# A change to a kernel

A Trainium2 kernel in raw Bass. Each change is traced through the code before it is run; then its result is given, and at the end why.

## The inputs

The reference program's inputs, by name, type and shape:

~~~text
L0_attn_x: float32 [8, 1024, 256]
L0_attn_W_dt: float32 [256, 256]
L0_attn_b_dt: float32 [256]
L0_attn_W_B: float32 [8, 256]
L0_attn_W_C: float32 [8, 256]
L0_attn_A_log: float32 [256, 8]
L0_attn_D_param: float32 [256]
L0_ffn_gate_w: float32 [15, 256]
L0_ffn_fc1_w: float32 [15, 512, 256]
L0_ffn_fc1_b: float32 [15, 512]
L0_ffn_geglu_mult: float32 [15, 256]
L0_ffn_fc2_w: float32 [15, 256, 256]
L0_ffn_fc2_b: float32 [15, 256]
L0_ffn_s_fc1_w: float32 [1024, 256]
L0_ffn_s_fc1_b: float32 [1024]
L0_ffn_s_geglu_mult: float32 [512]
L0_ffn_s_fc2_w: float32 [256, 512]
L0_ffn_s_fc2_b: float32 [256]
~~~

## The kernel

This version passes the check below. Parts that the changes do not touch are left out, as marked.

~~~python
from contextlib import ExitStack
import concourse.bass as bass
from concourse import mybir
F32 = mybir.dt.float32
I32 = mybir.dt.int32
U32 = mybir.dt.uint32
BF16 = mybir.dt.bfloat16
ALU = mybir.AluOpType
ACT = mybir.ActivationFunctionType
AX = mybir.AxisListType
ds = bass.ds
P = 128
EPS = 1e-5
DT_MID, DT_HALF = (0.1 + 0.001) / 2.0, (0.1 - 0.001) / 2.0
SHARP = 0.5
# ... lines 16 to 25 left out
def model_kernel(nc, x, W_dt_t, b_dt, W_bc_t, A_log, D_param, gate_t, fc1_t, fc1_b, mult_t, fc2_t,
                 fc2_b, s_fc1_t, s_fc1_b, s_mult, s_fc2_t, s_fc2_b, out):
    NB, T, D = x.shape
    N = A_log.shape[1]
# ... lines 30 to 32 left out
    TILES = TOK // P
# ... lines 34 to 55 left out
    with ExitStack() as ctx:
        def sb(name, shape, dt=F32):
            return ctx.enter_context(nc.sbuf_tensor(name, shape, dt))
        phase_sems = []
        phase_no = [0]
        def sem(name):
            phase_sems.append(nc.alloc_semaphore(f"{name}_of{phase_no[0]}"))
            return phase_sems[-1]
# ... lines 64 to 67 left out
        def wait(eng, signal, count):
            if not isinstance(count, int) or count > 0:
                eng.wait_ge(signal, count)
# ... lines 71 to 93 left out
        bank = ctx.enter_context(nc.psum_tensor("bank", [P, 8, 512], F32))
# ... lines 95 to 111 left out
        with ExitStack() as part:
            def sb(name, shape, dt=F32):
                return part.enter_context(nc.sbuf_tensor(name, shape, dt))
            a_neg = sb("a_neg", [P, KD, N])
            c_tok = sb("c_tok", [P, TILES, N])
# ... lines 117 to 120 left out
            def first_stage(order, held):
# ... lines 122 to 127 left out
                def sb(name, shape, dt=F32):
                    return weights_part.enter_context(nc.sbuf_tensor(f"{name}_in{held}", shape, dt))
# ... lines 130 to 135 left out
                def sb(name, shape, dt=F32):
                    return load_part.enter_context(nc.sbuf_tensor(f"{name}_in{held}", shape, dt))
# ... lines 138 to 148 left out
                parked = sems("parked")
# ... lines 150 to 161 left out
                with nc.Block() as block:
# ... lines 163 to 203 left out
                    def _(pool):
# ... lines 205 to 216 left out
                        def rstds(g, s):
# ... lines 218 to 220 left out
                            pool.tensor_scalar(rstd[s][:], meanvar[s][:, :, 1], EPS, None, ALU.add).then_inc(eps_added, 1)
# ... lines 222 to 229 left out
                        def add_skip(g, c):
                            pool.wait_ge(dx_made, g + 1)
                            pool.tensor_tensor(xin[c][:], xin[c][:], dx[c % 2][:], ALU.add).then_inc(skip_made, 1)
                        def add_log(j, s):
# ... lines 234 to 237 left out
                            pool.tensor_tensor(dt_j, dt_j, mag[s][:], ALU.add).then_inc(sp_made, 1)
# ... lines 239 to 253 left out
                    def _(dve):
# ... lines 255 to 272 left out
                        def positive(j, s):
# ... lines 274 to 277 left out
                            for e in range(KD):
                                last = dve.tensor_scalar(dts[:, e, kept_at(j)], bank[:, 2 * s + e, :], bdt[:, e:e + 1],
                                                         0.0, ALU.add, ALU.max)
                            last.then_inc(pos_made, 1)
                        def keep_c(j):
                            dve.wait_ge(c_turned, j + 1)
                            dve.tensor_copy(c_tok[:, ds(order[j] * GT, GT), :],
# ... lines 285 to 351 left out
                    def _(act):
                        act.wait_ge(c_loaded, 80)
                        act.activation(a_neg[:], a_neg[:], ACT.Tanh, scale=SHARP / (A_HALF + 1e-8)).then_inc(c_a, 1)
                        act.wait_ge(c_a, 1)
                        act.activation(a_neg[:], a_neg[:], ACT.Exp, scale=A_HALF / SHARP).then_inc(c_a, 1)
# ... lines 357 to 360 left out
                        def normalise(g, c):
# ... lines 362 to 366 left out
                            for i in range(GT):
                                last = act.activation(xn[s][:, i, :], xin[c][:, i, :], ACT.Identity, bias=off[s][:, i:i + 1],
                                                      scale=rstd[s][:, i:i + 1])
                            last.then_inc(xn_made, 1)
                        def copy_xT(g):
                            act.wait_ge(xn_turned, g + 1)
                            if g >= 2 * held:
                                act.wait_ge(parked[g % 2], 32 * ((g - 2 * held) // 2 + 1))
                            act.activation(xs[:, :, kept_at(g)], bank[:, 5:7, :], ACT.Copy).then_inc(xT_written, 1)
                        def logs(j, s):
                            act.wait_ge(projected, j + 1)
                            wait(act, c_turned, j - 3)
                            wait(act, bc_sent[j % 4], 16 * (j // 4))
                            act.activation(bc[j % 4][:], bank[0:2 * N, 4, :], ACT.Copy).then_inc(bc_kept, 1)
                            act.wait_ge(pos_made, j + 1)
                            wait(act, sp_made, j - 1)
                            settle(act)
                            for e in range(KD):
                                last = act.activation(mag[s][:, e, :], bank[:, 2 * s + e, :], ACT.Abs, bias=bdt[:, e:e + 1])
                            last.then_inc(mag_made, 1)
                            act.wait_ge(mag_made, j + 1)
                            act.activation(mag[s][:], mag[s][:], ACT.Exp, scale=-1.0).then_inc(e_made, 1)
                            act.wait_ge(e_made, j + 1)
                            act.activation(mag[s][:], mag[s][:], ACT.Ln, bias=one_col[:, 0:1]).then_inc(l_made, 1)
                        normalise(0, 0)
                        def step(it, c, g):
                            if g + 1 < GROUPS:
                                normalise(g + 1, (g + 1) % 4)
                            copy_xT(g)
                            if g > 1:
                                logs(g - 2, c % 2)
                        for g in range(GROUPS):
                            step(g // 4, g % 4, g)
                        logs(GROUPS - 2, 0)
                        logs(GROUPS - 1, 1)
                load_part.close()
                end_phase()
                weights_part.close()
            first_stage(list(range(2 * KEEP, GROUPS)) + list(range(2 * KEEP)), KEEP)
            held = KEEP * T
            gT4 = arena_x[:, 0:KD * held].rearrange("p (k b t) -> p k b t", k=KD, b=KEEP)
            dtT4 = arena_dt[:, 0:KD * held].rearrange("p (k b t) -> p k b t", k=KD, b=KEEP)
            fast_part = ExitStack()
            def sb(name, shape, dt=F32):
                return fast_part.enter_context(nc.sbuf_tensor(name, shape, dt))
            TB = T // P
            TH = T // 2
            STATES = 3
            state = [sb(f"state{s}", [P, KD, T]) for s in range(STATES)]
            BUFS = 3
            b_all = [sb(f"b_all{s}", [P, T]) for s in range(BUFS)]
# ... lines 418 to 423 stand in the diff
            sbx = sb("sbx", [P, 2 * KS])
            stats = sb("stats2", [P, GT, 6])
            meanvar = [sb(f"meanvar2_{s}", [P, GT, 2]) for s in range(2)]
            rstd = [sb(f"rstd2_{s}", [P, GT]) for s in range(2)]
            minus_mean = sb("minus_mean2", [P, GT])
            off = [sb(f"off2_{s}", [P, GT]) for s in range(2)]
            free_x, free_dt = [KD * held], [KD * held]
            def in_arena(arena, free, words):
                at = free[0]
                free[0] += words
                assert free[0] <= KD * TOK
                return arena[:, at:at + words]
            tanh_z = in_arena(arena_x, free_x, KD * T).rearrange("p (k t) -> p k t", k=KD)
            xnT = [in_arena(arena_x, free_x, KD * GN).rearrange("p (k t) -> p k t", k=KD) for _ in range(2)]
            xn2 = [in_arena(arena_x, free_x, GT * D).rearrange("p (i d) -> p i d", i=GT) for _ in range(2)]
            y_acc.append(in_arena(arena_dt, free_dt, TB * D).rearrange("p (t d) -> p t d", t=TB))
            sw1 = in_arena(arena_dt, free_dt, KD * 2 * FS).rearrange("p (k f) -> p k f", k=KD)
            HIDS = 3
            hid = [in_arena(arena_dt, free_dt, 2 * GN).rearrange("p (h t) -> p h t", h=2) for _ in range(HIDS)]
            assert free_dt[0] <= LOGITS_AT
            def decay(k):
# ... lines 445 to 450 stand in the diff
            b_loaded = sems("b_loaded", BUFS)
# ... lines 452 to 457 stand in the diff
            batch_loaded = sems("batch_loaded", 2)
            s_loaded, pads_made = sem("s_loaded"), sem("pads_made")
            st_made, ag_made, ep_made, mean_turned, rs_made, off_made = [sem(n) for n in (
                "st_made", "ag_made", "ep_made", "mean_turned", "rs_made", "off_made")]
            xn2_made, xn2_turned, xnT_made, logits_done, logits_kept = [sem(n) for n in (
                "xn2_made", "xn2_turned", "xnT_made", "logits_done", "logits_kept")]
            gate_done, x_done, gate_kept, x_kept = [sem(n) for n in ("gate_done", "x_done", "gate_kept", "x_kept")]
            xn2_stored, hid_stored = sems("xn2_stored"), sems("hid_stored", HIDS)
            UNITS = NB * N
            EARLY_SLOTS = EARLY * KS
            MEASURED, ROOTED, NORMALISED, TURNED, COPIED, FIRST_SLOT = 10, 12, 11, 11, 12, 12
            def group_at(j, after):
                g = (j - after) // KS
                return [g] if (j - after) % KS == 0 and 0 <= g < EARLY else []
            def slot_at(j):
                q = j - FIRST_SLOT
                return [q] if 0 <= q < EARLY_SLOTS else []
            with nc.Block() as block:
                @block.scalar
                def _(act):
                    act.preload_act_table_set("exp_and_others")
                    def clamp_dt(b):
                        if b >= KEEP:
                            act.wait_ge(batch_loaded[b % 2], 32 * ((b - KEEP) // 2 + 1))
                        dt_b = dtT4[:, :, b % KEEP, :]
                        act.activation(dt_b, dt_b, ACT.Tanh, bias=tanh_bias[:, 0:1],
                                       scale=SHARP / (DT_HALF + 1e-8)).then_inc(dt_tanh, 1)
                    def make_dt(b):
                        act.wait_ge(dt_tanh, b + 1)
                        dt_b = dtT4[:, :, b % KEEP, :]
                        act.activation(dt_b, dt_b, ACT.Identity, bias=dt_mid[:, 0:1],
                                       scale=DT_HALF / SHARP).then_inc(dt_made, 1)
                    def tanhs(j):
                        b, n = j // N, j % N
                        if n == 0:
                            act.wait_ge(dt_made, b + 1)
                        wait(act, decay_made, 2 * j)
                        for k in range(KD):
                            last = act.activation(tanh_z[:, k, :], dtT4[:, k, b % KEEP, :], ACT.Tanh, scale=a_neg[:, k, n:n + 1])
                        last.then_inc(tanh_made, 1)
                    def exps(j, k):
# ... lines 499 to 504 stand in the diff
                        if n == 0:
                            wait(act, sq_summed, b - 1)
                            onto = sq[b % 2]
                        else:
                            before_last = (j - 2) // N * (N - 1) + (j - 2) % N
                            wait(act, sq_made, before_last)
                            onto = sq_one[j % 2]
                        act.activation(onto[:], state[j % STATES][:, :, 0:T:SEG], ACT.Square).then_inc(sq_taken, 1)
                    def keep_gate(q):
                        act.wait_ge(gate_done, q + 1)
                        wait(act, hid_stored[q % HIDS], 16 * (q // HIDS))
                        act.activation(hid[q % HIDS][:, 0, :], bank[:, FC, :], ACT.Copy).then_inc(gate_kept, 1)
                    def keep_x(q):
                        i = q % KS
                        act.wait_ge(x_done, q + 1)
                        act.activation(hid[q % HIDS][:, 1, :], bank[:, FC, :], ACT.Identity, bias=sbx[:, i:i + 1])\
                           .then_inc(x_kept, 1)
                    def copy_xnT(g, k):
                        act.wait_ge(xn2_turned, KD * g + k + 1)
                        if k == 0:
                            wait(act, x_done, KS * (g - 1))
                            wait(act, logits_done, g - 1)
                        act.activation(xnT[g % 2][:, k, :], bank[:, SHARED, :], ACT.Copy).then_inc(xnT_made, 1)
                    clamp_dt(0)
                    make_dt(0)
                    tanhs(0)
                    exps(0, 0)
                    exps(0, 1)
                    for j in range(UNITS):
                        b, n = j // N, j % N
                        for q in slot_at(j - 2):
                            keep_x(q)
                        if j + 1 < UNITS:
                            tanhs(j + 1)
                            exps(j + 1, 0)
                        for g in group_at(j, COPIED):
# ... lines 541 to 546 stand in the diff
                        for g in group_at(j, COPIED):
                            copy_xnT(g, 1)
                        if n == 3 and b + 1 < NB:
                            clamp_dt(b + 1)
                        if n == 4 and b + 1 < NB:
                            make_dt(b + 1)
                    for q in slot_at(UNITS - 2):
# ... lines 554 to 559 stand in the diff
                    pool.memset(all_logits, -3.0e38).then_inc(pads_made, 1)
                    def times_dt(b, k):
                        pool.wait_ge(dt_made, b + 1)
                        g_b = gT4[:, k, b % KEEP, :]
                        pool.tensor_tensor(g_b, g_b, dtT4[:, k, b % KEEP, :], ALU.mult).then_inc(g_made, 1)
                    def add_square(j):
                        b, n = j // N, j % N
                        pool.wait_ge(sq_taken, j + 1)
                        if n > 0:
                            wait(pool, sq_made, b * (N - 1) + n - 1)
                            pool.tensor_tensor(sq[b % 2][:], sq[b % 2][:], sq_one[j % 2][:], ALU.add).then_inc(sq_made, 1)
                    def rstds(g):
                        c = g % 2
                        pool.wait_ge(ag_made, g + 1)
                        wait(pool, xn2_made, g - 1)
                        pool.tensor_scalar(rstd[c][:], meanvar[c][:, :, 1], EPS, None, ALU.add).then_inc(ep_made, 1)
                        pool.wait_ge(ep_made, g + 1)
                        pool.tensor_scalar(minus_mean[:], meanvar[c][:, :, 0], -1.0, None, ALU.mult).then_inc(mean_turned, 1)
                        pool.tensor_tensor(rstd[c][:], rstd[c][:], minus_half[:].to_broadcast([P, GT]), ALU.pow)\
                            .then_inc(rs_made, 1)
                        pool.wait_ge(mean_turned, g + 1)
                        pool.wait_ge(rs_made, g + 1)
                        pool.tensor_tensor(off[c][:], minus_mean[:], rstd[c][:], ALU.mult).then_inc(off_made, 1)
                    def normalise(g):
                        pool.wait_ge(off_made, g + 1)
                        wait(pool, xn2_turned, KD * (g - 1))
                        wait(pool, xn2_stored[g % 2], 16 * (g // 2))
                        for i in range(GT):
# ... lines 588 to 593 stand in the diff
                        for hf in range(2):
                            here = slice(hf * TH, (hf + 1) * TH)
                            pool.wait_ge(b_loaded[j % BUFS], 16 * (j // BUFS + 1))
                            wait(pool, turned, BY_PE * (j - STATES) + (2 if hf == 0 else BY_PE))
                            wait(pool, sq_taken, j - STATES + 1)
                            if n == 0 and hf == 0:
                                pool.wait_ge(g_made, KD * (b + 1))
                            pool.tensor_tensor(
                                state[j % STATES][:, :, here], gT4[:, :, b % KEEP, here],
                                b_all[j % BUFS][:, here].unsqueeze(1).to_broadcast([P, KD, TH]), ALU.mult).then_inc(u_made, 1)
                        if j > 1:
# ... lines 605 to 620 stand in the diff
                                    bank[:, TURN + (BY_PE * j + q) % 2, i * D + k * P:i * D + (k + 1) * P],
                                    state[j % STATES][:, k, t // GT * CH + t % GT:(t // GT + 1) * CH:GT], ident[:])
                        last.then_inc(turned, 1)
                    def add_squares(b):
                        pe.wait_ge(sq_made, (N - 1) * (b + 1))
                        wait(pe, norms_checked, b)
                        wait(pe, xnT_made, KD * min(EARLY, 2 * b))
                        wait(pe, logits_kept, min(EARLY, 2 * b - 1))
                        for k in range(KD):
                            last = pe.matmul(norms_in_psum, ones[:], sq[b % 2][:, k, :], start=(k == 0), stop=(k == KD - 1))
                        last.then_inc(sq_summed, 1)
                    def fc1(q, h):
                        g, i = q // KS, q % KS
                        if h == 0:
                            pe.wait_ge(xnT_made, KD * (g + 1))
                            wait(pe, x_kept, q)
                        else:
                            pe.wait_ge(gate_kept, q + 1)
                        for k in range(KD):
                            last = pe.matmul(bank[:, FC, :], sw1[:, k, (FS, 0)[h] + i * P:(FS, 0)[h] + (i + 1) * P],
                                             xnT[g % 2][:, k, :], start=(k == 0), stop=(k == KD - 1))
                        last.then_inc((gate_done, x_done)[h], 1)
                    def logits(g):
                        wait(pe, norms_checked, (KS * g + FIRST_SLOT + 1) // N)
                        for i in range(GT):
                            for k in range(KD):
                                last = pe.matmul(bank[:, SHARED, i * (E + 1):i * (E + 1) + E], xnT[g % 2][:, k, i * P:(i + 1) * P],
                                                 sgate[:, k, :], start=(k == 0), stop=(k == KD - 1))
                        last.then_inc(logits_done, 1)
                    def turn_xn2(g, k):
                        pe.wait_ge(xn2_made, g + 1)
                        wait(pe, xnT_made, KD * g + k)
                        wait(pe, logits_kept, g)
                        wait(pe, norms_checked, (KS * g + TURNED) // N)
                        for i in range(GT):
                            last = pe.transpose(bank[:, SHARED, i * P:(i + 1) * P], xn2[g % 2][:, i, k * P:(k + 1) * P], ident[:])
                        last.then_inc(xn2_turned, 1)
                    pe.wait_ge(s_loaded, 48)
                    for j in range(UNITS):
                        turn(j, 0)
                        turn(j, 1)
                        if j > 0 and j % N == 0:
                            add_squares(j // N - 1)
                        for q in slot_at(j):
                            fc1(q, 0)
                        for g in group_at(j, TURNED):
                            turn_xn2(g, 0)
                        turn(j, 2)
                        turn(j, 3)
                        for g in group_at(j, TURNED):
                            turn_xn2(g, 1)
                        for q in slot_at(j):
                            fc1(q, 1)
                            if q % KS == 1:
                                logits(q // KS)
                    add_squares(NB - 1)
                @block.vector
                def _(dve):
                    dve.memset(in_bounds[:], 1.0).then_inc(bounds_clear, 1)
                    dve.wait_ge(bounds_clear, 1)
                    def check(b):
                        dve.wait_ge(sq_summed, b + 1)
                        dve.scalar_tensor_tensor(in_bounds[:], norms_in_psum, NORM2_SURE,
                                                 in_bounds[:], ALU.is_le, ALU.min).then_inc(norms_checked, 1)
                        dve.wait_ge(norms_checked, b + 1)
                    dve.wait_ge(dt_made, 1)
                    dve.tensor_tensor(gT4[:, 0, 0, :], gT4[:, 0, 0, :], dtT4[:, 0, 0, :], ALU.mult).then_inc(g_made, 1)
                    def scan(j, k):
                        dve.wait_ge(decay_made, 2 * j + k + 1)
                        dve.wait_ge(u_made, 2 * (j + 1))
                        h = state[j % STATES][:, k, :]
                        dve.tensor_tensor_scan(h, decay(k), h, 0.0, ALU.mult, ALU.add).then_inc(scanned, 1)
                    def add_y(j, q):
                        b, n = j // N, j % N
# ... lines 695 to 701 stand in the diff
                                c_tok[:, b * TB + t, n:n + 1], y_acc[b % ACCS][:, t, :], ALU.mult, ALU.add)
# ... lines 703 to 709 stand in the diff
                        wait(dve, off_made, g - 1)
                        for i in range(GT):
                            last = dve.bn_aggr(meanvar[g % 2][:, i, :], stats[:, i, :])
                        last.then_inc(ag_made, 1)
                    def keep_logits(g):
                        dve.wait_ge(logits_done, g + 1)
                        dve.wait_ge(pads_made, 1)
                        dve.tensor_copy(all_logits[:, g * GT:(g + 1) * GT, 0:E],
                                        bank[:, SHARED, 0:GT * (E + 1)].rearrange("p (i e) -> p i e", e=E + 1)[:, :, 0:E])\
                           .then_inc(logits_kept, 1)
                    for j in range(UNITS):
                        b, n = j // N, j % N
                        scan(j, 0)
                        if j > 0:
                            add_y(j - 1, 0)
                            add_y(j - 1, 1)
# ... lines 726 to 739 stand in the diff
                            keep_logits(g)
                    check(NB - 1)
                    dve.tensor_reduce(all_in[:], in_bounds[:], AX.X, ALU.min).then_inc(checked, 1)
                    dve.wait_ge(checked, 1)
                    dve.tensor_scalar(out_of_bounds[:], all_in[:], 0.5, None, ALU.is_lt).then_inc(checked, 1)
                    dve.wait_ge(checked, 2)
                @block.sync
                def _(sp):
                    def rows_of(t, b):
                        return t[b * T:(b + 1) * T, :].rearrange("(h p i) d -> p h i d", p=P, i=GT)
                    def halves(buf):
                        return buf[:].rearrange("p (h i) d -> p h i d", i=GT)
                    def load(b):
                        c = b % ACCS
                        wait(sp, acc_stored[c], 16 * (b // ACCS))
                        if b >= ACCS:
# ... lines 756 to 762 stand in the diff
                        wait(sp, u_made, 2 * (j - BUFS + 1))
                        sp.dma_start(b_all[j % BUFS][:], bc_rows[n, b * T:(b + 1) * T].partition_broadcast(P))\
                          .then_inc(b_loaded[j % BUFS], 16)
                    def load_batch(b):
                        c = b % KEEP
                        sp.wait_ge(scanned, 2 * N * (b - KEEP + 1))
                        wait(sp, batch_loaded[b % 2], 32 * ((b - KEEP) // 2))
                        sp.dma_start(gT4[:, :, c, :], x_parked[:, :, c * T:(c + 1) * T]).then_inc(batch_loaded[b % 2], 16)
                        sp.dma_start(dtT4[:, :, c, :], dt_parked[:, :, c * T:(c + 1) * T]).then_inc(batch_loaded[b % 2], 16)
                    def store_xn2(g):
                        sp.wait_ge(xn2_made, g + 1)
                        sp.dma_start(group_rows(x_norm, g), xn2[g % 2]).then_inc(xn2_stored[g % 2], 16)
                    def store_hid(q):
                        sp.wait_ge(gate_kept, q + 1)
                        sp.wait_ge(x_kept, q + 1)
                        sp.dma_start(hid_rows[q], hid[q % HIDS]).then_inc(hid_stored[q % HIDS], 16)
                    for j in range(BUFS):
                        load_b(j)
                    load(0)
                    load(1)
                    load(2)
                    sp.dma_start(sgate[:], gate_t.rearrange("(k p) e -> p k e", p=P)).then_inc(s_loaded, 16)
                    sp.dma_start(sw1, s_fc1_t.rearrange("(k p) f -> p k f", p=P)).then_inc(s_loaded, 16)
                    with nc.allow_non_contiguous_dma(reason="small constants, once"):
                        sp.dma_start(sbx[:], s_fc1_b.rearrange("(k p) -> p k", p=P)).then_inc(s_loaded, 16)
                    LATER = 5
                    for j in range(BUFS, UNITS + FIRST_SLOT + 2 + LATER + KS):
                        if j < UNITS:
                            load_b(j)
                        if j % N == 1 + LATER and N < j <= N * NB + 1 + LATER:
                            store(j // N - 1)
                        if j % N == LATER and j > N and j // N - 1 + KEEP < NB:
                            load_batch(j // N - 1 + KEEP)
                        if j >= 2 * N and (j - 2 * N) % N == LATER and j // N - 2 + ACCS < NB:
                            load(j // N - 2 + ACCS)
                        for g in group_at(j - LATER, NORMALISED + 1):
                            store_xn2(g)
                        for q in slot_at(j - LATER - 1):
                            store_hid(q)
                    for c in range(ACCS):
                        sp.wait_ge(acc_stored[c], 16 * len(range(c, NB, ACCS)))
                    for c in range(2):
                        sp.wait_ge(xn2_stored[c], 16 * len(range(c, EARLY, 2)))
                    for c in range(HIDS):
                        sp.wait_ge(hid_stored[c], 16 * len(range(c, EARLY_SLOTS, HIDS)))
            fast_part.close()
            end_phase()
            rescaled = nc.values_load(out_of_bounds[0:1, 0:1], min_val=0, max_val=1)
            with nc.If(rescaled > 0):
# ... lines 812 to 816 left out
                with nc.Block() as block:
                    @block.scalar
                    def _(act):
                        act.preload_act_table_set("exp_and_others")
                        for b in range(NB):
                            dt_b = dtT4[:, :, b, :]
                            act.activation(dt_b, dt_b, ACT.Tanh, bias=tanh_bias[:, 0:1],
                                           scale=SHARP / (DT_HALF + 1e-8)).then_inc(whole_tanh, 1)
                            act.wait_ge(whole_tanh, b + 1)
                            act.activation(dt_b, dt_b, ACT.Identity, bias=dt_mid[:, 0:1],
                                           scale=DT_HALF / SHARP).then_inc(whole_dt, 1)
# ... lines 828 to 835 left out
                def sb(name, shape, dt=F32):
                    return scan_part.enter_context(nc.sbuf_tensor(name, shape, dt))
# ... lines 838 to 848 left out
                scale = sb("scale", [P, NB])
# ... lines 850 to 867 left out
                with nc.Block() as block:
# ... lines 869 to 892 left out
                    def _(act):
                        act.preload_act_table_set("exp_and_others")
                        def body(it, s, seg, L):
# ... lines 896 to 899 left out
                            act.activation(z, z, ACT.Exp, scale=DA_HALF / SHARP).then_inc(dA_made[s], 1)
# ... lines 901 to 927 left out
                    def _(dve):
# ... lines 929 to 932 left out
                        def body(it, s, seg, L):
# ... lines 934 to 953 left out
                            dve.tensor_tensor(grid(h0), grid(t1), u3[:, :, :, 0], ALU.add).then_inc(h0_made, 1)
# ... lines 955 to 958 left out
                            dve.tensor_reduce(norm2[:], bank[:, 4, 0:W].rearrange("p (r b) -> p b r", r=R), AX.X,
                                              ALU.add).then_inc(norm2_made, 1)
                            dve.wait_ge(norm_made, seg + 1)
                            dve.tensor_scalar(norm[:], norm[:], 1e-8, None, ALU.add).then_inc(eps_in, 1)
                            dve.wait_ge(eps_in, seg + 1)
                            dve.reciprocal(scale[:], norm[:]).then_inc(inv_made, 1)
                            dve.wait_ge(inv_made, seg + 1)
                            dve.tensor_scalar(scale[:], scale[:], NORM_MAX, 1.0, ALU.mult, ALU.min).then_inc(scale_made, 1)
                            dve.wait_ge(scale_made, seg + 1)
                            dve.tensor_tensor(u3[:, :, :, 0], grid(h0), scale[:].unsqueeze(1).to_broadcast([P, R, NB]),
# ... lines 969 to 971 left out
                            dve.tensor_tensor_scan(h[:, 0:W * L], dA[s][:, 0:W * L], u[:, 0:W * L], 0.0, ALU.mult,
                                                   ALU.add).then_inc(scanned[s], 1)
# ... lines 974 to 984 left out
                            for k in range(KD):
                                last = dve.tensor_reduce(gT[:, k, :, at], cc[:, k].rearrange("p n b t -> p b t n"), AX.X,
                                                         ALU.add)
# ... lines 988 to 993 left out
                def sb(name, shape, dt=F32):
                    return turn_part.enter_context(nc.sbuf_tensor(name, shape, dt))
# ... lines 996 to 1000 left out
                with nc.Block() as block:
# ... lines 1002 to 1011 left out
                    def _(act):
                        def body(i):
                            wait(act, y_turned, i)
                            act.activation(ycp[:], xT[:, :, ds(i * P, P)], ACT.Copy).then_inc(y_copied, 1)
# ... lines 1016 to 1026 left out
                    def _(dve):
                        def body(i):
# ... lines 1029 to 1031 left out
                            dve.tensor_tensor(x2[:], xs[:], bank[:, 0, 0:D], ALU.add).then_inc(x2_made, 1)
# ... lines 1033 to 1036 left out
                def sb(name, shape, dt=F32):
                    return early_part.enter_context(nc.sbuf_tensor(name, shape, dt))
# ... lines 1039 to 1050 left out
                with nc.Block() as block:
# ... lines 1052 to 1069 left out
                    def _(pool):
                        pool.memset(all_logits, -3.0e38).then_inc(pads_made, 1)
                        for g in range(EARLY):
                            pool.wait_ge(ag_made, g + 1)
                            wait(pool, xn2_made, g)
                            pool.tensor_scalar(rstd[:], meanvar[:, :, 1], EPS, None, ALU.add).then_inc(ep_made, 1)
# ... lines 1076 to 1082 left out
                    def _(dve):
                        dve.wait_ge(s_loaded, 48)
                        for g in range(EARLY):
# ... lines 1086 to 1098 left out
                            for q in range(KS * g, KS * g + KS):
# ... lines 1100 to 1102 left out
                                dve.tensor_scalar(hid[:, 1, :], bank[:, 1, :], sbx[:, i:i + 1], None, ALU.add).then_inc(x_kept, 1)
                    @block.scalar
                    def _(act):
                        for g in range(EARLY):
# ... lines 1107 to 1109 left out
                            for i in range(GT):
                                last = act.activation(xn2[:, i, :], x2[:, i, :], ACT.Identity, bias=off[:, i:i + 1],
                                                      scale=rstd[:, i:i + 1])
# ... lines 1113 to 1116 left out
                            act.activation(xnT[:], bank[:, 4:6, :], ACT.Copy).then_inc(xnT_made, 1)
                            for q in range(KS * g, KS * g + KS):
                                act.wait_ge(gate_done, q + 1)
                                wait(act, hid_stored, 16 * q)
                                act.activation(hid[:, 0, :], bank[:, 0, :], ACT.Copy).then_inc(gate_kept, 1)
# ... lines 1122 to 1152 left out
        with ExitStack() as part:
            def sb(name, shape, dt=F32):
                return part.enter_context(nc.sbuf_tensor(name, shape, dt))
# ... lines 1156 to 1163 left out
            def sb(name, shape, dt=F32):
                return route_part.enter_context(nc.sbuf_tensor(name, shape, dt))
# ... lines 1166 to 1295 left out
            with nc.Block() as block:
# ... lines 1297 to 1354 left out
                def _(pool):
                    def rstds(n):
                        pool.wait_ge(ag_made, n + 1)
                        wait(pool, xn2_made, n)
                        pool.tensor_scalar(rstd[:], meanvar[:, :, 1], EPS, None, ALU.add).then_inc(ep_made, 1)
# ... lines 1360 to 1500 left out
                def _(act):
# ... lines 1502 to 1504 left out
                    def normalise(n):
# ... lines 1506 to 1508 left out
                        for i in range(GT):
                            last = act.activation(xn2[:, i, :], x2[n % 2][:, i, :], ACT.Identity,
                                                  bias=off[:, i:i + 1], scale=rstd[:, i:i + 1])
                        last.then_inc(xn2_made, 1)
                    def copy_xnT(n):
# ... lines 1514 to 1516 left out
                        act.activation(xnT[:], bank[:, 4:6, :], ACT.Copy).then_inc(xnT_made, 1)
                    def keep_fc1(e):
# ... lines 1519 to 1521 left out
                        act.activation(late_hid[e % 2][:, 0, :], bank[:, 0, :], ACT.Copy).then_inc(gate_kept, 1)
# ... lines 1523 to 1525 left out
                    def rows_into(j, p):
# ... lines 1527 to 1530 left out
                        act.activation(bank[:, (6, 2)[p], :].rearrange("p (i d) -> p i d", i=2),
                                       xm[j % 2][:, 2 * p:2 * p + 2, :], ACT.Copy).then_inc(rows_in, 1)
                    def one_hot(g, h):
# ... lines 1534 to 1537 left out
                        for m in range(HK):
                            last = act.activation(slot_hot[h][:, m, :], number[:, 0:P], ACT.Abs, scale=-1.0,
# ... lines 1540 to 1542 left out
                        for m in range(HK):
                            at = h * HK + m
                            last = act.activation(slot_hot[h][:, m, :], slot_hot[h][:, m, :], ACT.Relu,
                                                  scale=minus_no[g % 4][:, at:at + 1], bias=choice_no[g % 4][:, at:at + 1])
# ... lines 1547 to 1607 left out
                def _(dve):
# ... lines 1609 to 1632 left out
                    def choose(g):
# ... lines 1634 to 1641 left out
                        dve.scalar_tensor_tensor(choice_no[g % 4][:], best_f[s][:].rearrange("p i k -> p (i k)"), float(PER_EXPERT),
                                                 choice_all[:, ds(g * GK, GK)], ALU.mult, ALU.add).then_inc(no_made, 1)
# ... lines 1644 to 1651 left out
                        dve.tensor_reduce(taken[s], chosen[s].rearrange("p i k e -> p i e k"), AX.X, ALU.add)\
                           .then_inc(taken_made, 1)
                        dve.wait_ge(taken_made, g + 1)
                        for i in range(GT):
                            wait(dve, seen_made, GT * g + i)
                            onto = seen[s][:, i + 1, :] if i + 1 < GT else seen[1 - s][:, 0, :]
                            dve.tensor_tensor(onto, seen[s][:, i, :], taken[s][:, i, :], ALU.add).then_inc(seen_made, 1)
                    def rows(g):
# ... lines 1660 to 1668 left out
                        dve.tensor_reduce(picked[:], one_row, AX.X, ALU.add).then_inc(row_step, 1)
# ... lines 1670 to 1678 left out
                        dve.scalar_tensor_tensor(column[s][:], best_f[s][:].rearrange("p i k -> p (i k)"), float(RING_COLS),
                                                 slot_block[g % 4][:, 1, :], ALU.mult, ALU.add).then_inc(rows_made, 1)
# ... lines 1681 to 1698 left out
                    def add_out(j, p):
# ... lines 1700 to 1702 left out
                        dve.tensor_tensor(xm[j % 2][:, 2 * p:2 * p + 2, :], bank[:, (6, 2)[p], :].rearrange("p (i d) -> p i d", i=2),
                                          sb2[:].unsqueeze(1).to_broadcast([P, 2, D]), ALU.add).then_inc(acc_made, 1)
# ... lines 1705 to 1709 left out
                    def blocks():
                        table(dve.tensor_copy(blocks_i[:, FULL:FULL + GROUPS], counts_at[:, 0:GROUPS]))
                        table(dve.tensor_scalar(blocks_i[:, FROM:FROM + GROUPS + 1], counts_at, float(P - 1), None, ALU.add))
                        table(dve.tensor_scalar(blocks_i[:], blocks_i[:], 7, None, ALU.logical_shift_right))
                        dve.tensor_copy(blocks_at[:], blocks_i[:]).then_inc(blocks_made, 1)
                    def tiles_of_blocks():
# ... lines 1716 to 1719 left out
                        table(dve.tensor_scalar(ahead_f[:], full, -1.0, ring_no, ALU.mult, ALU.add))
# ... lines 1721 to 1726 left out
                        dve.tensor_tensor(to_newest[:], base, begun[:], ALU.add)
                        table(dve.tensor_copy(ahead_f[:], ahead_i[:]))
                        table(dve.scalar_tensor_tensor(to_newest[:], to_newest[:], -1.0, has_begun[:], ALU.add, ALU.mult))
                        dve.tensor_tensor(first_at[:], base, begun_at, ALU.subtract)
                        table(dve.tensor_tensor(block_no[:], ahead_f[:], full, ALU.add))
                        table(dve.tensor_tensor_scan(newest[:, 1:GROUPS + 1], none_begun[:], to_newest[:], 0.0, ALU.mult, ALU.add))
                        dve.tensor_tensor(begins[:], block_no[:], begun_at, ALU.is_ge)
                        table(dve.tensor_tensor(tile_of[:], first_at[:], block_no[:], ALU.add))
                        table(dve.tensor_tensor(tile_of[:], tile_of[:], newest[:, 0:GROUPS], ALU.subtract))
                        table(dve.tensor_tensor(tile_of[:], tile_of[:], begins[:], ALU.mult))
                        table(dve.tensor_tensor(tile_of[:], tile_of[:], newest[:, 0:GROUPS], ALU.add))
# ... lines 1738 to 1742 left out
                    def read_ids():
# ... lines 1744 to 1748 left out
                        table(dve.scalar_tensor_tensor(ids_f, ids[:], -1.0, empty, ALU.add, ALU.add))
# ... lines 1750 to 1793 left out
                    table(dve.tensor_reduce(z_sum[:], all_logits[:, :, 0:E], AX.X, ALU.add))
                    table(dve.reciprocal(z_sum[:], z_sum[:]))
                    table(dve.tensor_tensor(ek[:], ek[:], z_sum[:].unsqueeze(2).to_broadcast([P, TILES, TOPK]), ALU.mult))
                    table(dve.tensor_reduce(s_sum[:], ek[:], AX.X, ALU.add))
                    table(dve.tensor_scalar(s_sum[:], s_sum[:], 1e-20, None, ALU.add))
# ... lines 1799 to 1804 left out
            def sb(name, shape, dt=F32):
                return exp_part.enter_context(nc.sbuf_tensor(name, shape, dt))
# ... lines 1807 to 1832 left out
            with nc.Block() as block:
# ... lines 1834 to 1941 left out
                def _(act):
                    act.preload_act_table_set("gelu_and_others")
                    def xT_copy(c, j):
# ... lines 1945 to 1947 left out
                        act.activation(xgT[s][:], bank[:, s, 0:D].rearrange("p (k t) -> p k t", k=KD), ACT.Copy)\
# ... lines 1949 to 1957 left out
                    def step(it, c, j):
# ... lines 1959 to 1963 left out
                        act.activation(gluT[s][:], bank[:, 4 + s, 0:F].rearrange("p (k t) -> p k t", t=P), ACT.Copy)\
# ... lines 1965 to 1969 left out
                def _(dve):
# ... lines 1971 to 1976 left out
                    def add_bias(c, j):
# ... lines 1978 to 1981 left out
                        dve.tensor_tensor(hid[s][:], bank[:, 2 + s, :], b1[:, ds(e_no * (2 * F), 2 * F)],
                                          ALU.add).then_inc(hid_made, 1)
# ... lines 1984 to 1989 left out
                    def take_y(c, it, j):
# ... lines 1991 to 1993 left out
                        dve.tensor_tensor(ye[c % NB4][:], bank[:, 6 + c % 2, 0:D], b2[:, ds(e_no * D, D)], ALU.add)\
                           .then_inc(ye_made, 1)
                    def add_choice(m):
# ... lines 1997 to 2003 left out
                        onto = total_in[c][:, i, :]
                        dve.scalar_tensor_tensor(onto, y3_in[c][:, i, k * D:(k + 1) * D],
                                                 weight[:, n * HALF + i, k:k + 1], onto, ALU.mult, ALU.add).then_inc(added, 1)
# ... lines 2007 to 2059 left out
~~~

## The check

Each version is built for the chip and then run in the instruction-level simulator with its race detector on. The run must end, and the outputs must be finite and agree with the reference within bounds. A version can fail by a data race, a semaphore race, a deadlock, NaN or inf, wrong values, a read of memory that it has not written, or a refusal by the build. The simulator fills memory that was never written with NaN and refuses most reads of bytes that still belong to an earlier tile.

## Change 1, to the kernel above

~~~diff
--- before.py
+++ after.py
@@ -418,6 +418,7 @@
             sq = [sb(f"state_sq{s}", [P, KD, NORMS]) for s in range(2)]
             sq_one = [sb(f"sq_one{s}", [P, KD, NORMS]) for s in range(2)]
             ACCS = 3
+            scaled = [sb(f"scaled{s}", [P, 2 * D]) for s in range(2)]
             y_acc = [sb(f"y_acc{s}", [P, TB, D]) for s in range(2)]
             all_in = sb("all_in", [P, 1])
             sgate = sb("sgate", [P, KD, E])
@@ -445,6 +446,7 @@
                 return bank[:, 2 * k:2 * k + 2, :].rearrange("p b t -> p (b t)")
             TURN, FC, SHARED = 4, 6, 7
             STEPS = ((0, 1), (2, 3), (4, 5), (6, 7))
+            ON_DVE, ON_ACT = 3, 3
             BY_PE = len(STEPS)
             norms_in_psum = bank[:, SHARED, 64:64 + NORMS]
             tanh_made, decay_made, u_made = sem("z_tanh"), sem("decay_made"), sem("u_made")
@@ -452,6 +454,7 @@
             scanned, turned, y_added, sq_made, sq_summed = (
                 sem("scanned"), sem("turned"), sem("y_added"), sem("sq_made"), sem("sq_summed"))
             sq_taken = sem("sq_taken")
+            y_scaled, y_pooled = sem("y_scaled"), sem("y_pooled")
             norms_checked, bounds_clear, checked = sem("norms_checked"), sem("bounds_clear"), sem("checked")
             acc_loaded, acc_stored = sems("acc_loaded", ACCS), sems("acc_stored", ACCS)
             dt_tanh, dt_made, g_made = sem("dt_tanh"), sem("dt_made"), sem("g_made")
@@ -499,6 +502,15 @@
                         act.wait_ge(tanh_made, j + 1)
                         wait(act, scanned, 2 * (j - 1) + k + 1)
                         act.activation(decay(k), tanh_z[:, k, :], ACT.Exp, scale=DA_HALF / SHARP).then_inc(decay_made, 1)
+                    def scale_y(j):
+                        b, n = j // N, j % N
+                        act.wait_ge(turned, BY_PE * j + ON_ACT + 1)
+                        wait(act, y_pooled, j - 1)
+                        for i, t in enumerate(STEPS[ON_ACT]):
+                            last = act.activation(scaled[j % 2][:, i * D:(i + 1) * D],
+                                                  bank[:, TURN + (BY_PE * j + ON_ACT) % 2, i * D:(i + 1) * D], ACT.Copy,
+                                                  scale=c_tok[:, b * TB + t, n:n + 1])
+                        last.then_inc(y_scaled, 1)
                     def square(j):
                         b, n = j // N, j % N
                         act.wait_ge(scanned, 2 * (j + 1))
@@ -541,6 +553,8 @@
                             copy_xnT(g, 0)
                         for q in slot_at(j - 1):
                             keep_gate(q)
+                        if j > 0:
+                            scale_y(j - 1)
                         if j + 1 < UNITS:
                             exps(j + 1, 1)
                         square(j)
@@ -554,6 +568,8 @@
                         keep_x(q)
                     for q in slot_at(UNITS - 1):
                         keep_gate(q)
+                    scale_y(UNITS - 1)
+                    for q in slot_at(UNITS - 1):
                         keep_x(q)
                 @block.gpsimd
                 def _(pool):
@@ -588,6 +604,15 @@
                             last = pool.tensor_scalar(xn2[g % 2][:, i, :], y_acc[g // 2 % ACCS][:, g % 2 * GT + i, :],
                                                       rstd[g % 2][:, i:i + 1], off[g % 2][:, i:i + 1], ALU.mult, ALU.add)
                         last.then_inc(xn2_made, 1)
+                    def add_scaled(j):
+                        b, n = j // N, j % N
+                        if n == 0:
+                            pool.wait_ge(acc_loaded[b % ACCS], 16 * (b // ACCS + 1))
+                        pool.wait_ge(y_scaled, j + 1)
+                        wait(pool, y_pooled, j)
+                        onto = y_acc[b % ACCS][:, 6:8, :]
+                        pool.tensor_tensor(onto, onto, scaled[j % 2][:].rearrange("p (t d) -> p t d", t=2), ALU.add)\
+                            .then_inc(y_pooled, 1)
                     times_dt(0, 1)
                     for j in range(UNITS):
                         b, n = j // N, j % N
@@ -605,16 +630,24 @@
                             add_square(j - 2)
                         if n in (6, 7) and b + 1 < NB:
                             times_dt(b + 1, n - 6)
+                        if j > 2:
+                            add_scaled(j - 3)
                         for g in group_at(j, ROOTED):
                             rstds(g)
                             normalise(g)
+                    add_scaled(UNITS - 3)
                     add_square(UNITS - 2)
+                    add_scaled(UNITS - 2)
                     add_square(UNITS - 1)
+                    add_scaled(UNITS - 1)
                 @block.tensor
                 def _(pe):
                     def turn(j, q):
                         pe.wait_ge(scanned, 2 * (j + 1))
-                        wait(pe, y_added, BY_PE * j + q - 1)
+                        if q == 1:
+                            wait(pe, y_scaled, j)
+                        else:
+                            wait(pe, y_added, ON_DVE * j + q - (1 if q > 1 else 0))
                         for i, t in enumerate(STEPS[q]):
                             for k in range(KD):
                                 last = pe.transpose(
@@ -695,7 +728,7 @@
                         if n == 0 and q == 0:
                             dve.wait_ge(acc_loaded[b % ACCS], 16 * (b // ACCS + 1))
                         dve.wait_ge(turned, BY_PE * j + q + 1)
-                        wait(dve, y_added, BY_PE * (j - 1) + q + 1)
+                        wait(dve, y_added, ON_DVE * (j - 1) + q + 1)
                         for i, t in enumerate(STEPS[q]):
                             last = dve.scalar_tensor_tensor(
                                 y_acc[b % ACCS][:, t, :], bank[:, TURN + (BY_PE * j + q) % 2, i * D:(i + 1) * D],
@@ -703,7 +736,8 @@
                         last.then_inc(y_added, 1)
                     def measure(g):
                         b = g // 2
-                        dve.wait_ge(y_added, BY_PE * N * (b + 1))
+                        dve.wait_ge(y_added, ON_DVE * N * (b + 1))
+                        dve.wait_ge(y_pooled, N * (b + 1))
                         for i in range(GT):
                             dve.bn_stats(stats[:, i, :], y_acc[b % ACCS][:, g % 2 * GT + i, :]).then_inc(st_made, 1)
                         dve.wait_ge(st_made, GT * (g + 1))
@@ -726,14 +760,13 @@
                         scan(j, 1)
                         if j > 0:
                             add_y(j - 1, 2)
-                            add_y(j - 1, 3)
                         if n == 1 and b > 0:
                             check(b - 1)
                         for g in group_at(j, MEASURED):
                             measure(g)
                         for g in group_at(j, FIRST_SLOT + 3):
                             keep_logits(g)
-                    for q in range(BY_PE):
+                    for q in range(ON_DVE):
                         add_y(UNITS - 1, q)
                     for g in range(EARLY):
                         if KS * g + FIRST_SLOT + 3 >= UNITS:
@@ -756,7 +789,8 @@
                             sp.wait_ge(xn2_made, 2 * (b - ACCS + 1))
                         sp.dma_start(halves(y_acc[c]), rows_of(x_skip, b)).then_inc(acc_loaded[c], 16)
                     def store(b):
-                        sp.wait_ge(y_added, (b + 1) * (N * BY_PE))
+                        sp.wait_ge(y_added, (b + 1) * (N * ON_DVE))
+                        sp.wait_ge(y_pooled, N * (b + 1))
                         sp.dma_start(rows_of(x_mid, b), halves(y_acc[b % ACCS])).then_inc(acc_stored[b % ACCS], 16)
                     def load_b(j):
                         b, n = j // N, j % N
~~~

### Trace

1. The diff in order.
 - `scaled`: two fp32 SBUF tensors [P, 2*D].
 - `ON_DVE, ON_ACT = 3, 3`, with `BY_PE` unchanged.
 - New semaphores `y_scaled`, `y_pooled`.
 - ACT: `scale_y(j)` reads PSUM bank `TURN + (BY_PE*j+3) % 2`, writes `scaled[j%2]`; called for j-1 before `exps(j+1, 1)`, and once in the tail.
 - Pool: `add_scaled(j)` adds `scaled[j%2]` to `y_acc[b%ACCS][:, 6:8, :]`; called at lag 3, three times in the tail.
 - PE: `turn` waits change for every q.
 - DVE: `add_y` counts use 3 per unit, q=3 is dropped, `measure` also waits on `y_pooled`.
 - SP: `store` waits on both counters.

2. Sizes. `STEPS` covers t=0..7, so TB=8 and T=1024. `pe.transpose` for k at `k*P` into D columns, with PSUM decay banks 2k, 2k+1 for k=0,1, gives KD=2 and D=256. The `n == 4` and `n in (6, 7)` calls, plus measuring at 10 the units below N, point to N=8; two groups per batch give KS=4. Each `scaled` is 512 words, so growth is 4096 bytes per partition. The arenas and left-out tensors prevent an exact total; the largest visible fast tensors are state 24 KiB, b_all 12, y_acc 16. No printed line shows a shortage.

3. Is the 3-per-unit arithmetic right in `turn`? Banks alternate: q=0 and 2 use bank 4, q=1 and 3 use bank 5. For j=5:
 - q=0 needs the reader of unit 4 q=2 gone; the wait is y_added >= 15, which is 3*5, all of units 0..4.
 - q=1 overwrites unit 4 q=3, read by ACT; the wait is y_scaled >= 5, reached by `scale_y(4)`.
 - q=2 needs unit 5 q=0 added: 15+2-1=16.
 - q=3 needs unit 5 q=1 added: 17.
For j=0 the values are 0, 0, 1, 2; for j=63 they are 189, 63, 190, 191. Each count identifies the right previous reader.

4. Can ACT and DVE meet in bank 5, a collision per the Trainium skill's PSUM page? `scale_y(j)` waits `turned >= 4j+4`; turn(j,3) itself waited for DVE's q=1 add. DVE's next bank 5 read, `add_y(j+1, 1)`, waits for turned 4(j+1)+2, and turn(j+1,1) waited for y_scaled j+1. The three engines pass bank 5 in a chain. Decay uses banks 0..3, FC is 6, SHARED is 7.

5. `scaled` reuse. `scale_y(j)` waits `y_pooled >= j-1`; `add_scaled(j-2)` makes that value, and it was the last reader of the same parity. The two halves are written before `last.then_inc(y_scaled, 1)`; the skill's PSUM page states the ScalarE queue is strict FIFO, and the increment sits on the second activation. Index i=0 is t=6, i=1 is t=7, matching `6:8` with `(t d)`. The scale operand is `c_tok[:, b*TB+t, n:n+1]`, the same one DVE used, a [P,1] fp32 SBUF pointer. The skill's ScalarE page permits per-partition scale and PSUM input. GpSimd touches SBUF only: `y_acc` and `scaled`. `c_tok` is filled in the first stage.

6. `add_scaled` on `y_acc`. At n=0 it waits acc_loaded; for j=0 it runs at Pool iteration 3 with acc_loaded[0] >= 16. Each later one waits `y_pooled >= j`, ordering the read-modify-write across Pool cores. DVE writes t=0..5 only, disjoint. `add_y` waits 3(j-1)+q+1, exactly the same q's add of the preceding unit. Can a later load disturb this? `load(b+3)` waits acc_stored, the store waits `y_added >= 24(b+1)` and `y_pooled >= 8(b+1)`, so both adders have finished. That also closes repeated counts on acc_loaded: the increment for the next round follows Pool's n=0 wait.

7. Does `measure` deadlock? measure(0) is at DVE iteration 10 and needs y_pooled 8, from `add_scaled(7)` at Pool iteration 10. There Pool first makes u(10), waiting for turned 32, then add_square(8), needing square(8) in ACT iteration 8, then add_scaled(7), needing scale_y(7) in ACT iteration 8. None needs DVE beyond iteration 10's scans. Pool's `rstds(0)` is at 12 and waits for measure(0). For g=1, measure is at 14 and already has y_pooled 8; for g=2, at 18, it needs 16 from Pool iteration 18, before any rstds there (the next is at 20). No cycle.

8. ACT iteration j waits in `scale_y(j-1)` for turned 4j. turn(j-1,3) needs add_y(j-1,1), issued at DVE iteration j after scan(j,0); that needs `exps(j, 0)`, done in ACT iteration j-1. DVE's scan(j,1) needs `exps(j, 1)`, also from j-1. The y_pooled wait is j-2, made at Pool iteration j, which needs only scale_y(j-3) and square(j-2). These are earlier ACT work.

9. PE side waits around it. PE at 11+4g waits xn2_made from Pool 12+4g: that Pool iteration now runs add_scaled(9+4g) first, needing ACT iteration 10+4g and PE unit 9+4g, both earlier. fc1(q,0) at PE 12+q waits keep_x(q-1), at the start of ACT 13+q; the preceding scale_y(11+q) needs PE unit 11+q only. fc1(q,1) waits keep_gate(q) in ACT 13+q, before scale_y(12+q), whose turn(12+q,3) precedes fc1(q,1) on PE. add_squares at PE 8B waits add_square(8B-1), at Pool 8B+1 before that iteration's add_scaled; Pool 8B needs scale_y(8B-3), earlier. All progress.

10. Tail. ACT: keep_x, keep_gate, `scale_y(UNITS - 1)`, keep_x. PE's final turn(2) and turn(3) depend on fc1(q,0), whose x_kept comes from the first keep_x; DVE's three tail adds release turn(3). Pool handles UNITS-4 inside the loop, then UNITS-3, -2, -1: y_pooled ends at UNITS with no gap. scale_y(UNITS-1) needs y_pooled UNITS-2, from add_scaled(UNITS-3). The in-loop and tail DVE calls cover q=0..2 each.

11. SP. store(0) runs at SP iteration 14, whose load_b(14) waits u_made 24, Pool unit 11, beyond Pool 10. It delays only load_b(15). store(NB-1) waits y_added 24*NB and y_pooled 8*NB, both final totals. No printed y_added wait keeps BY_PE.

12. Weighing: counts, bank hand-offs, slot reuse and tails all close. The riskiest new access is ACT's bank 5 read, closed by `wait(pe, y_scaled, j)` before turn(j,1). Small remaining risks are the builder's view of `ACT.Copy` with a pointer scale and 4 KiB of space. The forecast is that it passes.

Verdict before the run: it passes the check (chance of passing: 85 in 100).

### Result

The version passed the check. It also gave the right result on a Trainium2 chip.

## Why change 1 passed

A near version deadlocked:

~~~text
DeadlockException: Deadlock detected!
simulate(): machine quiescent with 13 timeline(s) still parked — deadlock:
  Core 0: PE waits for ACT, ACT waits for PE.
  The program has branches, so an instruction said to be still to come may never run.
  Core 0: PE is stuck at I-6388 (Matmult, kernel.py:672): x_kept_of1 (Sem146) is 50 and must be >= 51. ACT I-3021 (Activation, kernel.py:532) would add 1, but comes 3 instructions after I-3017, where ACT is stuck; 1 more instruction would add to it.
[cut]
~~~

From that version to this one:

~~~diff
--- before.py
+++ after.py
@@ -565,9 +565,10 @@
                         if n == 4 and b + 1 < NB:
                             make_dt(b + 1)
-                    scale_y(UNITS - 1)
                     for q in slot_at(UNITS - 2):
                         keep_x(q)
                     for q in slot_at(UNITS - 1):
                         keep_gate(q)
+                    scale_y(UNITS - 1)
+                    for q in slot_at(UNITS - 1):
                         keep_x(q)
                 @block.gpsimd
~~~

The riskiest spot is the ACT tail, where the order of `scale_y(UNITS - 1)` and the last FC hand-offs matters. The message fits `UNITS` = 64. PE's unit 63 then runs `fc1(51, 0)` before `turn(63, 2)` and `turn(63, 3)`, and `fc1(51, 0)` has `wait(pe, x_kept, q)`, that is 51.

The 51st increment is `keep_x(50)`, from `for q in slot_at(UNITS - 2)`. `scale_y(63)` waits for `turned` at 256, which `turn(63, 3)` gives.

The near version put `scale_y(UNITS - 1)` ahead of that `keep_x`. The message shows the cycle: PE at I-6388 with `x_kept` 50 needing 51, and the increment at ACT I-3021, behind ACT's stuck I-3017. That I-3017 is `scale_y(63)` is likely; the message does not name its wait.

Here `keep_x(50)` and `keep_gate(51)` come first. PE can finish `fc1(51, 0)` and both turns, since DVE's tail adds supply `y_added` 190 and 191. `keep_x(51)` needs `fc1(51, 1)`, which PE issues after `turn(63, 3)`, so `scale_y` may precede it.

The deciding rule comes from the code's waits and in-order issue on each engine: an increment must not stand behind a wait that depends on it. In the loop, `keep_x` also opens each iteration, ahead of `scale_y(j - 1)`.

The trace in hindsight. Step 10 decided it: the final turns "depend on fc1(q,0), whose x_kept comes from the first keep_x". That is the near version's cycle; step 9 made the matching check inside the loop.

Three statements are false. Step 8, that Pool iteration j "needs only scale_y(j-3) and square(j-2)": it first makes u(j), which also waits for `b_loaded` and for `turned` at 4(j-2); both come from earlier work, so the conclusion stands. Step 10, "DVE's three tail adds release turn(3)": its wait is 191 = 189 + 2, so the first two suffice. Step 11, "It delays only load_b(15)": later SP work queues behind `store(0)` too, such as `store_xn2(0)` at 17 and `load(3)` at 21.

Step 2 inferred N = 8 and KS = 4; the message supports 64 units. The pass settles the doubts about space and `ACT.Copy` with a pointer scale; the separate chip run gave the right result.

To carry over. When a new cross-engine wait is added to a software-pipelined loop, trace the hand-written tail separately: for each wait there, check that every increment of its own engine that the awaited engine still needs before it gives the awaited one is issued ahead of it.
